# Expert routing and row placement: running fill folded into the count matmuls, page openings by rounding, weight normalisation moved to one pass after the bodies

A Trainium2 kernel in raw Bass, reviewed for correctness before it was run.

## The reference

~~~python
import numpy as np
import jax
import jax.numpy as jnp
def _softmax(x, axis=-1):
    return jax.nn.softmax(x, axis=axis)
def _gelu(x):
    return jax.nn.gelu(x, approximate=True)
def _silu(x):
    return jax.nn.silu(x)
def _sigmoid(x):
    return jax.nn.sigmoid(x)
def _layernorm(x, axis=-1, eps=1e-05):
    m = jnp.mean(x, axis=axis, keepdims=True)
    v = jnp.var(x, axis=axis, keepdims=True)
    return (x - m) / jnp.sqrt(v + eps)
def _scatter_add(tgt, idx, src, axis=0):
    return tgt.at[idx].add(src)
def _segment_sum(src, seg, n):
    return jax.ops.segment_sum(src, seg, n)
kernel_name = 'mk_xattn_ffn_d1_seqx_r8_1ece05'
def setup_inputs(seed: int=0):
    np.random.seed(seed)
    _w = jnp.asarray
    def _rec_inputs():
        import jax
        import jax.numpy as jnp
        _rk = jax.random.key(seed)
        x = 7.22e-05 + 1 * jax.random.normal(jax.random.fold_in(_rk, 1), (16, 256, 128), jnp.float32)
        _lenS = 256 - jax.random.randint(jax.random.fold_in(_rk, 7), (16,), 0, max(1, 256 // 4) + 1, jnp.int32)
        _lenS2 = 64 - jax.random.randint(jax.random.fold_in(_rk, 8), (16,), 0, max(1, 64 // 4) + 1, jnp.int32)
        _ctx_768P = jax.random.normal(jax.random.fold_in(_rk, 11), (16, 16, 96), jnp.float32)
        _ctx_768c = jax.random.dirichlet(jax.random.fold_in(_rk, 511), 0.3 * jnp.ones((16,), jnp.float32), (16, 64))
        _ctx_768t = jnp.einsum('bsk,bkd->bsd', _ctx_768c, _ctx_768P)
        _ctx_768t = _ctx_768t * jax.lax.rsqrt(jnp.mean(jnp.square(_ctx_768t)) + 1e-12) * 0.953939
        ctx_768 = -0.000191848 + 0.999787 * (_ctx_768t + 0.3 * jax.random.normal(jax.random.fold_in(_rk, 611), (16, 64, 96), jnp.float32))
        return (x, ctx_768)
    x, ctx_768 = _rec_inputs()
    def _L0_xattn_setup():
        import math
        import jax, jax.numpy as jnp
        import numpy as np
        B, SQ, SKV = (4, 256, 256)
        D_EMBED, D_CROSS, D_ATT, N_HEADS = (128, 96, 128, 16)
        D_HEAD = D_ATT // N_HEADS
        def _split_heads(t):
            b, s, _ = t.shape
            return t.reshape(b, s, N_HEADS, D_HEAD).transpose(0, 2, 1, 3)
        key = jax.random.key(seed)
        ks = jax.random.split(key, 10)
        s_e = 1.0 / math.sqrt(D_EMBED)
        s_c = 1.0 / math.sqrt(D_CROSS)
        s_a = 1.0 / math.sqrt(D_ATT)
        return {'x': jax.random.normal(ks[0], (B, SQ, D_EMBED), jnp.float32), 'y': jax.random.normal(ks[1], (B, SKV, D_CROSS), jnp.float32), 'Wq': jax.random.normal(ks[2], (D_EMBED, D_ATT), jnp.float32) * s_e, 'bq': jax.random.normal(ks[3], (D_ATT,), jnp.float32) * 0.01, 'Wk': jax.random.normal(ks[4], (D_CROSS, D_ATT), jnp.float32) * s_c, 'bk': jax.random.normal(ks[5], (D_ATT,), jnp.float32) * 0.01, 'Wv': jax.random.normal(ks[6], (D_CROSS, D_ATT), jnp.float32) * s_c, 'bv': jax.random.normal(ks[7], (D_ATT,), jnp.float32) * 0.01, 'Wo': jax.random.normal(ks[8], (D_ATT, D_EMBED), jnp.float32) * s_a, 'bo': jax.random.normal(ks[9], (D_EMBED,), jnp.float32) * 0.01}
    _L0_xattn_all = _L0_xattn_setup()
    _L0_xattn_in = {k: v for k, v in _L0_xattn_all.items() if k in ('Wq', 'bq', 'Wk', 'bk', 'Wv', 'bv', 'Wo', 'bo')}
    del _L0_xattn_all
    def _L0_ffn_setup():
        import jax, jax.numpy as jnp
        import numpy as np
        from jax import lax
        HIDDEN = 128
        INTER = 64
        E = 64
        K = 6
        G = 8
        TG = 4
        NSH = 2
        ISH = INTER * NSH
        def _moe_forward(hidden_states, gate_w, gate_bias, eg_w, eu_w, ed_w, sg_w, su_w, sd_w):
            B, S, H = hidden_states.shape
            x = hidden_states.reshape(-1, H)
            T = x.shape[0]
            shared = jax.nn.silu(x @ sg_w.T) * (x @ su_w.T) @ sd_w.T
            logits = x @ gate_w.T
            scores = jax.nn.sigmoid(logits) + gate_bias
            group_scores = scores.reshape(T, G, E // G).max(axis=-1)
            _, sel_groups = lax.top_k(group_scores, TG)
            group_mask = jnp.zeros((T, G), scores.dtype).at[jnp.arange(T)[:, None], sel_groups].set(1.0)
            mask = jnp.repeat(group_mask, E // G, axis=1)
            masked_scores = scores * mask
            topk_w, topk_i = lax.top_k(masked_scores, K)
            topk_w = topk_w / (topk_w.sum(axis=-1, keepdims=True) + 1e-08)
            comb = jnp.zeros((T, E), x.dtype).at[jnp.arange(T)[:, None], topk_i].add(topk_w)
            h = jax.nn.silu(jnp.einsum('th,eih->eti', x, eg_w)) * jnp.einsum('th,eih->eti', x, eu_w)
            routed = jnp.einsum('eti,ehi,te->th', h, ed_w, comb)
            return (shared + routed).reshape(B, S, H)
        key = jax.random.key(seed)
        ks = jax.random.split(key, 9)
        s = 0.02
        return {'hidden_states': jax.random.normal(ks[0], (1, 128, HIDDEN), jnp.float32), 'gate_w': jax.random.normal(ks[1], (E, HIDDEN), jnp.float32) * s, 'gate_bias': jnp.zeros((E,), jnp.float32), 'eg_w': jax.random.normal(ks[2], (E, INTER, HIDDEN), jnp.float32) * s, 'eu_w': jax.random.normal(ks[3], (E, INTER, HIDDEN), jnp.float32) * s, 'ed_w': jax.random.normal(ks[4], (E, HIDDEN, INTER), jnp.float32) * s, 'sg_w': jax.random.normal(ks[5], (ISH, HIDDEN), jnp.float32) * s, 'su_w': jax.random.normal(ks[6], (ISH, HIDDEN), jnp.float32) * s, 'sd_w': jax.random.normal(ks[7], (HIDDEN, ISH), jnp.float32) * s}
    _L0_ffn_all = _L0_ffn_setup()
    _L0_ffn_in = {k: v for k, v in _L0_ffn_all.items() if k in ('gate_w', 'gate_bias', 'eg_w', 'eu_w', 'ed_w', 'sg_w', 'su_w', 'sd_w')}
    del _L0_ffn_all
    return {'x': x, 'ctx_768': ctx_768, 'L0_xattn_Wq': _L0_xattn_in['Wq'], 'L0_xattn_bq': _L0_xattn_in['bq'], 'L0_xattn_Wk': _L0_xattn_in['Wk'], 'L0_xattn_bk': _L0_xattn_in['bk'], 'L0_xattn_Wv': _L0_xattn_in['Wv'], 'L0_xattn_bv': _L0_xattn_in['bv'], 'L0_xattn_Wo': _L0_xattn_in['Wo'], 'L0_xattn_bo': _L0_xattn_in['bo'], 'L0_ffn_gate_w': _L0_ffn_in['gate_w'], 'L0_ffn_gate_bias': _L0_ffn_in['gate_bias'], 'L0_ffn_eg_w': _L0_ffn_in['eg_w'], 'L0_ffn_eu_w': _L0_ffn_in['eu_w'], 'L0_ffn_ed_w': _L0_ffn_in['ed_w'], 'L0_ffn_sg_w': _L0_ffn_in['sg_w'], 'L0_ffn_su_w': _L0_ffn_in['su_w'], 'L0_ffn_sd_w': _L0_ffn_in['sd_w']}
def reference(x, ctx_768, L0_xattn_Wq, L0_xattn_bq, L0_xattn_Wk, L0_xattn_bk, L0_xattn_Wv, L0_xattn_bv, L0_xattn_Wo, L0_xattn_bo, L0_ffn_gate_w, L0_ffn_gate_bias, L0_ffn_eg_w, L0_ffn_eu_w, L0_ffn_ed_w, L0_ffn_sg_w, L0_ffn_su_w, L0_ffn_sd_w):
    import jax
    import jax.numpy as jnp
    def _L0_xattn_ref(x, y, Wq, bq, Wk, bk, Wv, bv, Wo, bo):
        import math
        import jax, jax.numpy as jnp
        import numpy as np
        B, SQ, SKV = (4, 256, 256)
        D_EMBED, D_CROSS, D_ATT, N_HEADS = (128, 96, 128, 16)
        D_HEAD = D_ATT // N_HEADS
        def _split_heads(t):
            b, s, _ = t.shape
            return t.reshape(b, s, N_HEADS, D_HEAD).transpose(0, 2, 1, 3)
        q = _split_heads(x @ Wq + bq)
        k = _split_heads(y @ Wk + bk)
        v = _split_heads(y @ Wv + bv)
        scale = 1.0 / math.sqrt(D_HEAD)
        scores = jnp.einsum('bhqd,bhkd->bhqk', q, k) * scale
        weights = jax.nn.softmax(scores, axis=-1)
        out = jnp.einsum('bhqk,bhkd->bhqd', weights, v)
        out = out.transpose(0, 2, 1, 3).reshape(x.shape[0], x.shape[1], D_ATT)
        return out @ Wo + bo
    def _L0_ffn_ref(hidden_states, gate_w, gate_bias, eg_w, eu_w, ed_w, sg_w, su_w, sd_w):
        import jax, jax.numpy as jnp
        import numpy as np
        from jax import lax
        HIDDEN = 128
        INTER = 64
        E = 64
        K = 6
        G = 8
        TG = 4
        NSH = 2
        ISH = INTER * NSH
        def _moe_forward(hidden_states, gate_w, gate_bias, eg_w, eu_w, ed_w, sg_w, su_w, sd_w):
            B, S, H = hidden_states.shape
            x = hidden_states.reshape(-1, H)
            T = x.shape[0]
            shared = jax.nn.silu(x @ sg_w.T) * (x @ su_w.T) @ sd_w.T
            logits = x @ gate_w.T
            scores = jax.nn.sigmoid(logits) + gate_bias
            group_scores = scores.reshape(T, G, E // G).max(axis=-1)
            _, sel_groups = lax.top_k(group_scores, TG)
            group_mask = jnp.zeros((T, G), scores.dtype).at[jnp.arange(T)[:, None], sel_groups].set(1.0)
            mask = jnp.repeat(group_mask, E // G, axis=1)
            masked_scores = scores * mask
            topk_w, topk_i = lax.top_k(masked_scores, K)
            topk_w = topk_w / (topk_w.sum(axis=-1, keepdims=True) + 1e-08)
            comb = jnp.zeros((T, E), x.dtype).at[jnp.arange(T)[:, None], topk_i].add(topk_w)
            h = jax.nn.silu(jnp.einsum('th,eih->eti', x, eg_w)) * jnp.einsum('th,eih->eti', x, eu_w)
            routed = jnp.einsum('eti,ehi,te->th', h, ed_w, comb)
            return (shared + routed).reshape(B, S, H)
        return _moe_forward(hidden_states, gate_w, gate_bias, eg_w, eu_w, ed_w, sg_w, su_w, sd_w)
    x = x + _L0_xattn_ref(_layernorm(x, axis=-1), ctx_768, L0_xattn_Wq, L0_xattn_bq, L0_xattn_Wk, L0_xattn_bk, L0_xattn_Wv, L0_xattn_bv, L0_xattn_Wo, L0_xattn_bo)
    x = x + _L0_ffn_ref(_layernorm(x, axis=-1), L0_ffn_gate_w, L0_ffn_gate_bias, L0_ffn_eg_w, L0_ffn_eu_w, L0_ffn_ed_w, L0_ffn_sg_w, L0_ffn_su_w, L0_ffn_sd_w)
    return x
_drawn_inputs = setup_inputs
def setup_inputs(seed=0):
    import zlib
    import numpy as np
    out = dict(_drawn_inputs(seed))
    spreads = {'L0_ffn_gate_bias': (0.0, 0.8)}
    factors = {'L0_xattn_bq': 8.0,
     'L0_xattn_bk': 8.0,
     'L0_xattn_bv': 6.351,
     'L0_xattn_bo': 5.77,
     'L0_ffn_gate_w': 8.0,
     'L0_ffn_eg_w': 8.0,
     'L0_ffn_eu_w': 8.0,
     'L0_ffn_ed_w': 8.0,
     'L0_ffn_sg_w': 8.0,
     'L0_ffn_su_w': 8.0,
     'L0_ffn_sd_w': 8.0}
    for name, (base, spread) in spreads.items():
        noise = np.random.default_rng([zlib.crc32(name.encode()), seed]).standard_normal(out[name].shape)
        drawn = base * np.exp(spread * noise) if base else spread * noise
        out[name] = jnp.asarray(drawn.astype(out[name].dtype))
    for name, factor in factors.items():
        out[name] = (out[name] * factor).astype(out[name].dtype)
    return out
~~~

## The kernel before

This version passed the check below.

Parts that the change does not touch are left out, as marked.

~~~python
from contextlib import ExitStack
import numpy as np
import concourse.bass as bass
from concourse import mybir
F32 = mybir.dt.float32
BF16 = mybir.dt.bfloat16
I32 = mybir.dt.int32
U32 = mybir.dt.uint32
ALU = mybir.AluOpType
ACT = mybir.ActivationFunctionType
AX = mybir.AxisListType
P = 128
B = 16
TPB = 2
TOK = TPB * P
KV = 64
D = 128
DC = 96
NH = 16
DH = D // NH
HP = NH // 2
VW = 32
PARTS = 3
BIAS_STEPS = 1 + PARTS ** 2
RG = 4
HR = NH // RG
CHUNK = 2 * TOK
E = 64
INTER = 64
G = 8
TOPK = 6
QUAD = 4
SLOTS = 4
YS_SLOTS = 4
U = P // 2
MOST_OPENED = TOK // U
HALVES = P // U
PAGES = (2 * E + B * TOK * TOPK // U) // HALVES
SPLIT = B - 4
SPLIT_UNITS = E + SPLIT * TOK * TOPK // U
NQ = PAGES // QUAD
OLD_PAGES = SPLIT_UNITS // HALVES
NEW_PAGES = PAGES - OLD_PAGES
HELD = E // (HALVES * QUAD)
SPLIT_QUAD = SPLIT_UNITS // HALVES // QUAD
UNIT_TILES = (SPLIT_UNITS - E + P - 1) // P
CODES = HALVES * P // (HALVES * QUAD)
FILL = B * TOK * TOPK // P // B
OLD_FILLS = 1 + OLD_PAGES // FILL
FILLS = OLD_FILLS + 1 + NEW_PAGES // FILL
FIRST_SUM = (E // HALVES + FILL) // QUAD + 4
STORE_BEHIND = SLOTS + 2
FIRST_STORE = FIRST_SUM + 2 * TPB + STORE_BEHIND
GATHERS_A_QUAD = TOPK // 2
FIRST_BEAT = FIRST_SUM - 6
LANDED_AT = FIRST_SUM - 3
MOST_A_QUAD = 4
SHARED_FIRST = 2
CODES_AT = 2
SHARED_AT = FIRST_SUM - 3
SCALE = 1.0 / float(np.sqrt(DH))
EPS = 1e-5
BIG = 3.0e38
TAKEN = -1.0e38
ROUTE_STEPS = 18
PLACE_STEPS = 19
VBUFS = 3
X_PIECES = ((0, 1), (1, 2), (2, 4), (4, 8), (8, 12), (12, 16))
CTX_PIECES = ((0, 1), (1, 2), (2, 6), (6, 16))
UPFRONT = 5
MADE = 9
XN2_SLOTS = 6
A_BATCH = TPB * TOPK
SENT_A_TURN = 10
HELD_BACK = 5
def build(nc, x, ctx_cols, wq, bq, wk, bk, wv, bv, wo, bo, gate_cols, gate_bias, expert_gu, expert_d, shared_gu, shared_d, out, old_pages, new_pages, old_results, new_results):
    with ExitStack() as ctx:
        def sb(name, shape, dt=F32):
            return ctx.enter_context(nc.sbuf_tensor(name, shape, dt))
        def ps(name, cols):
            return ctx.enter_context(nc.psum_tensor(name, [P, cols], F32))
        def sem(name):
            return ctx.enter_context(nc.semaphore(name))
# ... lines 84 to 146 left out
        o_t = sb("o_t", [P, TOK])
        xn2 = [sb(f"xn2_{i}", [P, TPB, D]) for i in range(XN2_SLOTS)]
        sig = sb("sig", [P, TPB, E])
        score = sb("score", [P, TPB, E])
        grp = sb("grp", [P, TPB, G + 4])
        grp_top = sb("grp_top", [P, TPB, 8])
        grp_rep = sb("grp_rep", [P, TPB, G + 4])
        msk = sb("msk", [P, TPB, E + 2])
        msk_rep = sb("msk_rep", [P, TPB, E + 2])
        top = sb("top", [P, TPB, 8])
        top_at = sb("top_at", [P, TPB, 8], U32)
        wsum = sb("wsum", [P, TPB])
        weight = sb("weight", [P, B * TPB, TOPK])
        chosen = sb("chosen", [P, TPB, E], BF16)
        ranks = sb("ranks", [P, TPB + 1, E])
        fill = sb("fill", [P, E])
        base2 = sb("base2", [P, E])
        next_page = sb("next_page", [P, B, E])
        first_page = sb("first_page", [P, 1])
        rank = sb("rank", [P, TPB, E])
        filled_to = sb("filled_to", [P, E])
        full = sb("full", [P, E])
        opens = sb("opens", [P, E])
        first = sb("first", [P, E])
        jump = sb("jump", [P, E])
        jumped = sb("jumped", [P, TPB, E])
        row = sb("row", [P, TPB, E])
        move = sb("move", [P, E])
        iota_h = sb("iota_h", [P, E], BF16)
        expert_h = sb("expert_h", [P, TPB, TOPK], BF16)
        is_expert = sb("is_expert", [P, TPB, TOPK, E], BF16)
        picked = sb("picked", [P, TPB, TOPK, E])
        place_i = sb("place_i", [P, B * TPB, TOPK], I32)
        pg_all = sb("pg", [P, SLOTS * QUAD, D])
        pg = [pg_all[:, j * QUAD:(j + 1) * QUAD, :] for j in range(SLOTS)]
        ones_e = sb("ones_e", [P, E])
        unit = sb("unit", [P, UNIT_TILES])
        at_or_under = sb("at_or_under", [P, SPLIT, E], BF16)
        opened_by = sb("opened_by", [P, UNIT_TILES + 1])
# ... lines 186 to 215 left out
        scores_done, mx_done, mxt_done, less_ready = sem("scores_done"), sem("mx_done"), sem("mxt_done"), sem("less_ready")
        masks_made = sem("masks_made")
        chunk_done, p_ready, pv_done = sem("chunk_done"), sem("p_ready"), sem("pv_done")
        raw_ready, back_done = sem("raw_ready"), sem("back_done")
        rsum_done, o_ready, ot_done, ot_ready = sem("rsum_done"), sem("o_ready"), sem("ot_done"), sem("ot_ready")
        wo_done, x2_done = sem("wo_done"), sem("x2_done")
        xn2_ready, x2t_done, x2t_ready = sem("xn2_ready"), sem("x2t_done"), sem("x2t_ready")
        logit_done, sig_ready, route, chosen_ready = sem("logit_done"), sem("sig_ready"), sem("route"), sem("chosen_ready")
        ranks_done, ranks_ready, placed = sem("ranks_done"), sem("ranks_ready"), sem("placed")
        place_ready, digits_made, counted, codes_done, codes_ready = sem("place_ready"), sem("digits_made"), sem("counted"), sem("codes_done"), sem("codes_ready")
        scattered = [sem(f"scattered{i}") for i in range(XN2_SLOTS)]
        page_in = [sem(f"page_in{j}") for j in range(SLOTS)]
        y_out = [sem(f"y_out{j}") for j in range(SLOTS)]
        pxt_done, pxt_ready, gu_done, act_ready, h_ready = sem("pxt_done"), sem("pxt_ready"), sem("gu_done"), sem("act_ready"), sem("h_ready")
        y_done, y_ready, h_zeroed = sem("y_done"), sem("y_ready"), sem("h_zeroed")
        gu_lower, gu_upper, d_lower, d_upper = sem("gu_lower"), sem("gu_upper"), sem("d_lower"), sem("d_upper")
        sh_in, sh_silu, sh_ready, sh_done, sh_added = sem("sh_in"), sem("sh_silu"), sem("sh_ready"), sem("sh_done"), sem("sh_added")
        sh_bank = (bank_r, bank_w)
        fresh = sem("fresh")
# ... lines 235 to 248 left out
        def fills_before(b):
            if b < SPLIT:
                return 1 + (pages_before(b) - OLD_PAGES % FILL + FILL - 1) // FILL
            return OLD_FILLS + 1 + (pages_before(b) - OLD_PAGES - NEW_PAGES % FILL + FILL - 1) // FILL
        def quad_in(both, q):
            new = q >= SPLIT_QUAD
            at = q - SPLIT_QUAD if new else q
# ... lines 256 to 276 left out
        FIRST_BODY, BODIES_END = -3, B + 3
# ... lines 278 to 281 left out
        def _(sp):
# ... lines 283 to 288 left out
            def load_experts(w):
# ... lines 290 to 292 left out
                last = w == B - 1
                sp.dma_start(w_d[INTER:2 * INTER, 4 * w:4 * w + 4 - last, :], expert_d[:, 4 * w + 1:4 * w + 5 - last, :]).then_inc(experts_in, 16)
                if last:
                    sp.dma_start(w_d[INTER:2 * INTER, E - 1:E, :], expert_d[:, 0:1, :]).then_inc(experts_in, 16)
# ... lines 297 to 361 left out
        def _(pool):
# ... lines 363 to 374 left out
            pool.memset(minus_half[:, :], -0.5).then_inc(made, 1)
            pool.memset(grp[:, :, G:], BIG).then_inc(made, 1)
            pool.memset(msk[:, :, E:], BIG).then_inc(made, 1)
            pool.wait_ge(zeroed, 3)
            pool.affine_select(out=before[:, :], in_=before[:, :], compare_op=ALU.is_ge, fill=0.0, base=-1,
                               pattern=[[1, P]], channel_multiplier=-1).then_inc(made, 1)
            pool.iota(iota_e[:, :], [[1, E]], base=0, channel_multiplier=0,
                      allow_small_or_imprecise_dtypes=True).then_inc(made, 1)
            pool.iota(base2[:, :], [[U, E]], base=U, channel_multiplier=0,
                      allow_small_or_imprecise_dtypes=True).then_inc(made, 1)
            pool.iota(unit[:, :], [[P, UNIT_TILES]], base=E, channel_multiplier=1,
                      allow_small_or_imprecise_dtypes=True).then_inc(made, 1)
            for i in range(VBUFS):
                pool.memset(v_s[i][:, :, :], 0.0).then_inc(values_zeroed, 1)
# ... lines 389 to 397 left out
            def scatter(n, t, k):
                if t == 0 and k == 0:
                    pool.wait_ge(place_ready, n + 1)
                    pool.wait_ge(xn2_ready, TPB * (n + 1))
                    pool.wait_ge(prefilled, 16 * fills_before(n))
                pool.indirect_dma_start(out=(new_pages if n >= SPLIT else old_pages)[:, :], out_offset=bass.IndirectOffsetOnAxis(
                    ap=place_i[:, TPB * n + t, k:k + 1], axis=0), in_=xn2[n % XN2_SLOTS][:, t, :],
                    in_offset=None).then_inc(scattered[n % XN2_SLOTS], 16)
            def sent_by(b):
                return max(0, SENT_A_TURN * (b - 2) - HELD_BACK)
# ... lines 408 to 474 left out
        def _(act):
# ... lines 476 to 592 left out
            def fetch_gu_upper(q):
                act.wait_ge(codes_ready, 1)
                v = nc.values_load(code_of(q, 1), engines=(mybir.EngineType.Activation,), min_val=0,
                                   max_val=E ** QUAD - 1,
# ... lines 597 to 638 left out
        def _(dve):
# ... lines 640 to 647 left out
            for g in range(QUAD):
                if g == 0:
                    dve.tensor_copy(digits[:, :, :], digit_at[:, :, 0, :]).then_inc(digits_made, 1)
                else:
                    dve.wait_ge(digits_made, g)
                    dve.scalar_tensor_tensor(out=digits[:, :, :], in0=digit_at[:, :, g, :], scalar=float(E ** g), in1=digits[:, :, :],
                                             op0=ALU.mult, op1=ALU.add).then_inc(digits_made, 1)
            for j in range(2):
                dve.memset(h_t[j][:, :, :, :], 0.0).then_inc(h_zeroed, 1)
# ... lines 657 to 661 left out
            for u in range(2):
                dve.tensor_reduce(mask_r[:, 2 * u:2 * u + 2], head_mask[:, :].rearrange("p (r u v) -> p u v r", r=RG, u=2)[:, 1 - u, :, :],
                                  AX.X, ALU.add).then_inc(masks_made, 1)
            dve.wait_ge(masks_made, 2)
            for u in range(2):
# ... lines 667 to 678 left out
            def maxima(b, j):
                dve.tensor_reduce(minus_max[:, j, :].rearrange("p (r u s) -> p r u s", r=RG, u=2)[:, :, :, 0:2],
                                  bank_s[:, :].rearrange("p (r t u v k) -> p r t u v k", r=RG, t=TPB, u=2, k=KV)[:, :, j, :, :, :], AX.X,
                                  ALU.max, negate=True).then_inc(mx_done, 1)
            def routing(n, fillers):
                at = {}
                def chained(name, ins):
                    at[name] = len(at) + 1
                    ins.then_inc(route, 1)
                def after(name):
                    dve.wait_ge(route, n * ROUTE_STEPS + at[name])
                def filler():
                    if fillers:
# ... lines 692 to 709 left out
                    after(("kept", t))
                    chained(("masked", t), dve.scalar_tensor_tensor(
                        out=msk[:, t, 0:E].rearrange("p (g e) -> p g e", g=G),
                        in0=grp_rep[:, t, 0:G].unsqueeze(2).to_broadcast([P, G, E // G]), scalar=TAKEN,
                        in1=score[:, t, :].rearrange("p (g e) -> p g e", g=G), op0=ALU.is_lt, op1=ALU.mult))
                filler()
                after(("masked", 1))
                filler()
                for t in range(TPB):
                    chained(("top", t), dve.max(top[:, t, :], msk[:, t, :]))
                after(("top", 1))
                chained("sum", dve.tensor_reduce(wsum[:, :], top[:, :, 8 - TOPK:8], AX.X, ALU.add))
                for t in range(TPB):
                    chained(("chosen", t), dve.match_replace(msk_rep[:, t, :], top[:, t, :], msk[:, t, :], -BIG))
                    chained(("index", t), dve.max_index(top_at[:, t, :], top[:, t, :], msk[:, t, :]))
                after("sum")
                chained("divisor", dve.tensor_scalar(wsum[:, :], wsum[:, :], 1e-8, None, ALU.add))
                after(("chosen", 1))
                dve.tensor_scalar(chosen[:, :, :], msk_rep[:, :, 0:E], TAKEN, None, ALU.is_lt).then_inc(chosen_ready, 1)
                after("divisor")
                chained("factor", dve.reciprocal(wsum[:, :], wsum[:, :]))
                after("factor")
                chained("weight", dve.tensor_tensor(weight[:, TPB * n:TPB * (n + 1), :], top[:, :, 8 - TOPK:8],
                                                    wsum[:, :].unsqueeze(2).to_broadcast([P, TPB, TOPK]), ALU.mult))
                assert len(at) == ROUTE_STEPS
            places_at = {}
            def place_step(n, name, ins):
                places_at.setdefault(name, len(places_at) + 1)
                ins.then_inc(placed, 1)
            def after_place_step(n, name):
                dve.wait_ge(placed, PLACE_STEPS * n + places_at[name])
            nothing = lambda: None
            def find_rows(n, midway):
                chained = lambda name, ins: place_step(n, name, ins)
                after = lambda name: after_place_step(n, name)
                both = lambda t: t[:, :].unsqueeze(1).to_broadcast([P, TPB, E])
                dve.wait_ge(ranks_ready, n + 1)
                if n > 0:
                    dve.wait_ge(placed, PLACE_STEPS * n)
                if n == SPLIT:
                    dve.memset(fill[:, :], 0.0).then_inc(fresh, 1)
                    dve.tensor_scalar(base2[:, :], iota_e[:, :], 1.0, float(U), ALU.add, ALU.mult).then_inc(fresh, 1)
                    dve.wait_ge(fresh, 2)
                chained("filled_to", dve.tensor_tensor(filled_to[:, :], ranks[:, TPB, :], fill[:, :], ALU.add))
                chained("rank", dve.tensor_tensor(rank[:, :, :], ranks[:, 0:TPB, :], both(fill), ALU.add))
                chained("expert", dve.tensor_copy(expert_h[:, :, :], top_at[:, :, 8 - TOPK:8]))
                after("filled_to")
                chained("full", dve.tensor_scalar(full[:, :], filled_to[:, :], float(U), None, ALU.is_gt))
                after("rank")
                chained("row_here", dve.scalar_tensor_tensor(out=row[:, :, :], in0=rank[:, :, :], scalar=-float(U),
                                                             in1=both(base2), op0=ALU.add, op1=ALU.add))
                after("full")
                more = full
                for m in range(2, MOST_OPENED + 1):
                    chained(("opens", m), dve.scalar_tensor_tensor(out=opens[:, :], in0=filled_to[:, :], scalar=float(m * U),
                                                                   in1=more[:, :], op0=ALU.is_gt, op1=ALU.add))
                    more = opens
                    after(("opens", m))
                last_page = first_page[:, :] if n in (0, SPLIT) else next_page[:, n - 1, E - 1:E]
                chained("pages", dve.tensor_tensor_scan(next_page[:, n, :], opens[:, :], zeros[:, :], last_page, ALU.add, ALU.add))
                chained("fill", dve.scalar_tensor_tensor(out=fill[:, :], in0=opens[:, :], scalar=-float(U),
                                                         in1=filled_to[:, :], op0=ALU.mult, op1=ALU.add))
                midway()
                after("pages")
                chained("first", dve.tensor_tensor(first[:, :], next_page[:, n, :], opens[:, :], ALU.subtract))
                experts = lambda t: t.unsqueeze(3).to_broadcast([P, TPB, TOPK, E])
                chained("is_expert", dve.tensor_tensor(
                    is_expert[:, :, :, :], iota_h[:, :].unsqueeze(1).unsqueeze(1).to_broadcast([P, TPB, TOPK, E]),
                    experts(expert_h[:, :, :]), ALU.is_equal))
                after("first")
                chained("jump", dve.scalar_tensor_tensor(out=jump[:, :], in0=first[:, :], scalar=float(U),
                                                         in1=base2[:, :], op0=ALU.mult, op1=ALU.subtract))
                chained("on", dve.scalar_tensor_tensor(out=base2[:, :], in0=opens[:, :], scalar=float(U), in1=base2[:, :],
                                                       op0=ALU.mult, op1=ALU.add))
                after("jump")
                chained("jumped", dve.scalar_tensor_tensor(out=jumped[:, :, :], in0=rank[:, :, :], scalar=float(U),
                                                           in1=both(jump), op0=ALU.is_ge, op1=ALU.mult))
                chained("move", dve.tensor_tensor(move[:, :], jump[:, :], full[:, :], ALU.mult))
                after("jumped")
                chained("row", dve.tensor_tensor(row[:, :, :], row[:, :, :], jumped[:, :, :], ALU.add))
                after("move")
                chained("base2", dve.tensor_tensor(base2[:, :], base2[:, :], move[:, :], ALU.add))
            def pick_rows(n):
                after_place_step(n, "row")
                if n > 0:
                    dve.wait_ge(place_ready, n)
                place_step(n, "pick", dve.tensor_tensor(picked[:, :, :, :], is_expert[:, :, :, :],
                                                        row[:, :, :].unsqueeze(2).to_broadcast([P, TPB, TOPK, E]), ALU.mult))
                assert len(places_at) == PLACE_STEPS
            def places_to_int(n):
                after_place_step(n, "pick")
                with nc.allow_low_precision(reason="one row of at most 2 ** 15 and zeros are exact in float32"):
                    dve.tensor_reduce(place_i[:, TPB * n:TPB * (n + 1), :], picked[:, :, :, :], AX.X, ALU.add).then_inc(place_ready, 1)
            pv = bank_o[:, :].rearrange("p (a e) -> p a e", e=VW)[:, :, 0:2 * (DH + 1)].rearrange("p a (v e) -> p a v e", e=DH + 1)
            def sum_inverse(b):
                dve.wait_ge(back_done, b + 1)
                dve.reciprocal(rsum[:, :].rearrange("p (a v) -> p a v", v=2), pv[:, :, :, DH]).then_inc(rsum_done, 1)
            def divide_by_sum(b):
                dve.wait_ge(rsum_done, b + 1)
                dve.tensor_tensor(o_s[:, :, :].rearrange("p (a v) d -> p a v d", v=2), pv[:, :, :, 0:DH],
                                  rsum[:, :].rearrange("p (a v) -> p a v", v=2).unsqueeze(3).to_broadcast([P, TPB * HP, 2, DH]),
                                  ALU.mult).then_inc(o_ready, 1)
            def add_attention(b):
                dve.wait_ge(wo_done, b + 1)
                xt = xb[:, bass.ds(TPB * b, TPB), :]
                dve.tensor_tensor(xt, bank_o[:, TOK:2 * TOK].rearrange("p (t h) -> p t h", h=D), xt, ALU.add).then_inc(x2_done, 1)
            def residual_stats(n):
                for t in range(TPB):
# ... lines 818 to 825 left out
            def deviations(b):
# ... lines 827 to 831 left out
                if b > FIRST_BODY:
                    dve.wait_ge(rstd_done, b + 3)
                dve.tensor_scalar(ve[:, part], mv[:, part, 1], EPS, None, ALU.add).then_inc(ve_done, 1)
            def shifts(b):
                part = norms(b)
                dve.wait_ge(rstd_done, b + 4)
                dve.scalar_tensor_tensor(out=nmr[b % 2][:, part], in0=mv[:, part, 0], scalar=-1.0, in1=rstd[b % 2][:, part],
                                         op0=ALU.mult, op1=ALU.mult).then_inc(nmr_done, 1)
            def both_maxima(b):
                dve.wait_ge(scores_done, b + 1)
                for j in range(TPB):
                    maxima(b, j)
            def less_max(b):
                dve.wait_ge(mxt_done, b + 1)
                for u in range(2):
                    dve.scalar_tensor_tensor(out=q_less[u][:, :], in0=bank_s[:, RG * CHUNK - TOK:], scalar=half_mask[:, u:u + 1],
                                             in1=q_t[b % 2][:, :], op0=ALU.mult, op1=ALU.add).then_inc(less_ready, 1)
            def places_first(b):
                shifts(b)
# ... lines 851 to 916 left out
            dve.scalar_tensor_tensor(out=bkm_s[:, :], in0=mask_r[:, :], scalar=bk_s[:, 0:1], in1=below[:, :],
                                     op0=ALU.mult, op1=ALU.add).then_inc(dve_made, 1)
            body(FIRST_BODY + 1)
            dve.wait_ge(out_in, 48)
            dve.tensor_scalar(bv_rep[:, :], wo_s[:, :], 0.0, bv_s[:, 0:1], ALU.mult, ALU.add).then_inc(bvrep_ready, 1)
            body(FIRST_BODY + 2)
            dve.wait_ge(bias_done, 1)
            dve.tensor_tensor(bias_s[:, :].rearrange("p (t h) -> p t h", h=D), bank_o[:, 0:TPB * D].rearrange("p (t h) -> p t h", h=D),
                              bo_s[:, :].unsqueeze(1).to_broadcast([P, TPB, D]), ALU.add).then_inc(bias_part, 1)
            dve.wait_ge(bias_part, 1)
            steps = 1
# ... lines 928 to 935 left out
                    rows = slice(g * VW, (g + 1) * VW)
                    dve.tensor_tensor(bias_rest[rows, :], left[rows, :], bias_h[rows, :], ALU.subtract).then_inc(bias_part, 1)
                    steps += 1
                dve.wait_ge(bias_part, steps)
                left = bias_rest
            dve.wait_ge(gate_in, 32)
            dve.tensor_scalar(gb_half[:, :], gb_s[:, :], 0.5, None, ALU.add)
            for b in range(FIRST_BODY + 3, BODIES_END):
                body(b)
            def count_units():
                for c in range(UNIT_TILES + 1):
                    batches, tile = (slice(0, SPLIT), c) if c < UNIT_TILES else (slice(SPLIT, B), 0)
                    size = batches.stop - batches.start
                    if c > 0:
                        dve.wait_ge(counted, 2 * c)
                    dve.scalar_tensor_tensor(out=at_or_under[:, 0:size, :], in0=next_page[:, batches, :], scalar=unit[:, tile:tile + 1],
                                             in1=ones_e[:, :].unsqueeze(1).to_broadcast([P, size, E]), op0=ALU.is_le, op1=ALU.mult,
                                             accum_out=opened_by[:, c:c + 1]).then_inc(counted, 1)
                    dve.wait_ge(counted, 2 * c + 1)
                    dve.scalar_tensor_tensor(out=at_or_under[:, 0:1, 0:size].rearrange("p a b -> p (a b)"), in0=next_page[:, batches, E - 1],
                                             scalar=unit[:, tile:tile + 1], in1=ones_e[:, 0:size], op0=ALU.is_le, op1=ALU.mult,
                                             accum_out=batches_by[:, c:c + 1]).then_inc(counted, 1)
                dve.wait_ge(counted, 2 * (UNIT_TILES + 1))
                dve.scalar_tensor_tensor(out=unit_expert[:, :], in0=batches_by[:, :], scalar=-float(E), in1=opened_by[:, :],
                                         op0=ALU.mult, op1=ALU.add).then_inc(counted, 1)
            def keep_codes():
                dve.wait_ge(codes_done, 1)
                dve.tensor_copy(codes[:, :], bank_w[0:1, 0:(UNIT_TILES + 1) * CODES]).then_inc(codes_ready, 1)
            lower_experts = {}
            def fetch_gu_lower(q):
                dve.wait_ge(codes_ready, 1)
                v = nc.values_load(code_of(q, 0), engines=(mybir.EngineType.DVE,), min_val=0,
                                   max_val=E ** QUAD - 1,
# ... lines 969 to 976 left out
                if q >= 3:
                    dve.wait_ge(y_done, q - 2)
                for g, e in enumerate(lower_experts.pop(q)):
                    copied = dve.tensor_copy(d_now[q % 3][0:INTER, g, :],
                                             w_d[0:INTER, bass.ds(e, 1), :].rearrange("p e h -> p (e h)"))
                copied.then_inc(d_lower, 1)
            def combine(n):
                dve.wait_ge(ys_in[n % YS_SLOTS], 16 * TOPK * (n // YS_SLOTS + 1))
                dve.wait_ge(sh_added, n // TPB + 1)
                xt = xb[:, n, :]
                for k in range(TOPK):
                    if k > 0:
                        dve.wait_ge(added, (TOPK - 1) * n + k)
                    part = dve.scalar_tensor_tensor(out=xt, in0=ys[n % YS_SLOTS][:, k, :], scalar=weight[:, n, k:k + 1], in1=xt,
                                                    op0=ALU.mult, op1=ALU.add)
                    part.then_inc(added if k < TOPK - 1 else summed, 1)
            def combine_next(q):
                n, odd = divmod(q - FIRST_SUM, 2)
                if n >= 0 and not odd:
                    combine(n)
            def quad(q):
# ... lines 998 to 1000 left out
                for h in range(HALVES):
                    dve.tensor_tensor(h_t[q % 2][h * INTER:(h + 1) * INTER, :, h, :],
                                      gu_ps[q % 2][INTER:2 * INTER, :].rearrange("p (g h t) -> p g h t", g=QUAD, h=HALVES)[:, :, h, :],
                                      s_act[:, :, h, :], ALU.mult).then_inc(h_ready, 1)
                if q == 0:
                    for b in range(SHARED_FIRST):
                        shared_sum(b)
                    count_units()
                if q == CODES_AT + 1:
                    keep_codes()
                if q + 2 < NQ and held(q + 2) is None:
                    fetch_gu_lower(q + 2)
                    fetch_d_lower(q + 2)
                b, odd = shared_of(q)
                if b is not None:
                    shared_sum(b) if odd else shared_product(b)
                combine_next(q)
            def shared_product(b):
                dve.wait_ge(sh_silu, b + 1)
                if b >= 2:
                    dve.wait_ge(sh_done, b - 1)
                dve.tensor_tensor(sh_h[b % 2][:, :], sh_bank[b % 2][:, TOK:2 * TOK], sh_act[b % 2][:, :],
                                  ALU.mult).then_inc(sh_ready, 1)
            def shared_sum(b):
                dve.wait_ge(sh_done, b + 1)
                xt = xb[:, bass.ds(TPB * b, TPB), :]
                dve.tensor_tensor(xt, sh_bank[b % 2][:, 0:TOK].rearrange("p (t h) -> p t h", h=D), xt, ALU.add).then_inc(sh_added, 1)
            dve.wait_ge(route, ROUTE_STEPS * B)
            dve.wait_ge(placed, PLACE_STEPS * B)
            dve.wait_ge(experts_in, 48 * B + 16)
            for b in range(SHARED_FIRST):
# ... lines 1032 to 1037 left out
        def _(pe):
            def transposes(outs, ins, done):
                for o, i in zip(outs, ins):
                    k = i.shape[0]
                    last = pe.transpose(o, i, ident[0:k, 0:k])
                last.then_inc(done, 1)
            def mm(dst, w, v):
                return pe.matmul(dst, w, v, start=True, stop=True)
            def transpose_x(n):
# ... lines 1047 to 1052 left out
            def project(n):
# ... lines 1054 to 1060 left out
                mm(bank_q[:, TOK:TOK + KV], wk_s[:, :], ctx_t[:, n, 0:KV])
                mm(bank_q[:, TOK + KV:TOK + KV + D], ctx_t[:, n, :], wv_s[:, :]).then_inc(qkv_done, 1)
            def transpose_x2(n):
                pe.wait_ge(xn2_ready, TPB * (n + 1))
                pe.wait_ge(ranks_ready, n)
                transposes([bank_r[:, t * P:(t + 1) * P] for t in range(TPB)], [xn2[n % XN2_SLOTS][:, t, :] for t in range(TPB)], x2t_done)
            def logits(n):
                pe.wait_ge(x2t_ready, n + 1)
                if n == 0:
                    pe.wait_ge(gate_in, 32)
                for t in range(TPB):
                    last = mm(bank_r[:, TOK + t * E:TOK + (t + 1) * E], x_all[:, n * TOK + t * P:n * TOK + (t + 1) * P], gw_t[:, :])
                last.then_inc(logit_done, 1)
            def count_choosers(n):
                pe.wait_ge(chosen_ready, n + 1)
                mm(bank_r[:, 0:E], before_h[:, :], chosen[:, 0, :])
                pe.matmul(bank_r[:, E:2 * E], before_h[:, :], chosen[:, 1, :], start=True, stop=False)
                pe.matmul(bank_r[:, E:2 * E], ones_h[:, :], chosen[:, 0, :], start=False, stop=True)
                pe.matmul(bank_r[:, 2 * E:3 * E], ones_h[:, :], chosen[:, 0, :], start=True, stop=False)
                pe.matmul(bank_r[:, 2 * E:3 * E], ones_h[:, :], chosen[:, 1, :], start=False, stop=True).then_inc(ranks_done, 1)
            def scores(b):
                pe.wait_ge(q_ready, b + 1)
                pe.wait_ge(kexp_ready, HR * (b + 1))
                if b > 0:
                    pe.wait_ge(p_ready, RG * b)
                for j in range(TPB):
                    for r in range(RG):
                        rows = slice(r * VW, (r + 1) * VW)
                        last = mm(chunk[r][:, j * TOK:(j + 1) * TOK], q_t[b % 2][rows, j * P:(j + 1) * P], k_exp[b % 2][rows, :])
                last.then_inc(scores_done, 1)
            def transpose_max(b):
                pe.wait_ge(mx_done, TPB * (b + 1))
# ... lines 1093 to 1105 left out
            def values(b):
# ... lines 1107 to 1112 left out
                for a in range(HP):
                    j, half = a % RG, a // RG
                    last = mm(bank_o[j * VW:(j + 1) * VW, half * TOK:(half + 1) * TOK], v_s[b % VBUFS][:, a, :],
                              p_t[:, a // 2, (1 - a % 2) * TOK:(2 - a % 2) * TOK])
                last.then_inc(pv_done, 1)
            def transpose_back(b):
                pe.wait_ge(raw_ready, b + 1)
# ... lines 1120 to 1126 left out
            def out_projection(b):
# ... lines 1128 to 1130 left out
                for t in range(TPB):
                    last = pe.matmul(bank_o[:, TOK + t * D:TOK + (t + 1) * D], o_t[:, t * P:(t + 1) * P], wo_s[:, :],
                                     start=False, stop=t == TPB - 1)
                last.then_inc(wo_done, 1)
            def filling_body(b):
                values(b - 1)
# ... lines 1137 to 1180 left out
            for t in range(TPB):
                last = mm(bank_o[:, t * D:(t + 1) * D], bv_rep[:, :], wo_s[:, :])
            last.then_inc(bias_done, 1)
            pe.wait_ge(dve_made, 2)
            for b in range(FIRST_BODY + 2, BODIES_END):
# ... lines 1186 to 1191 left out
            def gate_up(q):
# ... lines 1193 to 1197 left out
                for u in range(HALVES * QUAD):
                    g, h = divmod(u, HALVES)
                    gu = gu_now[q % 2][:, g, h, :] if first is None else w_gu[:, first + u, :]
                    last = mm(gu_ps[q % 2][:, u * U:(u + 1) * U], gu, pxt[q % 2][:, u * U:(u + 1) * U])
                last.then_inc(gu_done, 1)
            def down(q):
                pe.wait_ge(h_ready, HALVES * (q + 1))
# ... lines 1205 to 1210 left out
                for g in range(QUAD):
                    d = d_now[q % 3][:, g, :] if first is None else w_d[:, first + HALVES * g, :]
                    last = mm(y_ps[q % 2][:, g * D:(g + 1) * D], h_t[q % 2][:, g, :, :].rearrange("p h t -> p (h t)"), d)
                last.then_inc(y_done, 1)
            def shared_gate_up(b):
                cols = slice(b * TOK, (b + 1) * TOK)
                if b >= 2:
                    pe.wait_ge(sh_added, b - 1)
                    pe.wait_ge(codes_ready, 1)
                mm(sh_bank[b % 2][:, 0:TOK], sg_t[:, :], x_all[:, cols])
                mm(sh_bank[b % 2][:, TOK:2 * TOK], su_t[:, :], x_all[:, cols]).then_inc(sh_in, 1)
            def shared_down(b):
                pe.wait_ge(sh_ready, b + 1)
# ... lines 1224 to 1226 left out
            def pack_codes():
                pe.wait_ge(counted, 2 * (UNIT_TILES + 1) + 1)
                pe.wait_ge(sh_added, SHARED_FIRST)
                pe.wait_ge(digits_made, QUAD)
                for c in range(UNIT_TILES + 1):
                    last = mm(bank_w[0:1, c * CODES:(c + 1) * CODES], unit_expert[:, c:c + 1], digits[:, :, :].rearrange("p q h -> p (q h)"))
                last.then_inc(codes_done, 1)
            pe.wait_ge(p_ready, RG * B)
            pe.wait_ge(x2_done, B)
# ... lines 1236 to 1260 left out
INPUTS = ["x", "ctx_768", "L0_xattn_Wq", "L0_xattn_bq", "L0_xattn_Wk", "L0_xattn_bk", "L0_xattn_Wv", "L0_xattn_bv",
          "L0_xattn_Wo", "L0_xattn_bo", "L0_ffn_gate_w", "L0_ffn_gate_bias", "L0_ffn_eg_w", "L0_ffn_eu_w",
          "L0_ffn_ed_w", "L0_ffn_sg_w", "L0_ffn_su_w", "L0_ffn_sd_w"]
def kernel(**inputs):
# ... lines 1265 to 1277 left out
    for name, a in layouts.items():
        a = np.ascontiguousarray(a)
        arrays[f"in_{name}"] = a
        args.append(nc.dram_tensor(f"in_{name}", a.shape, mybir.dt.from_np(a.dtype), kind="ExternalInput").ap())
    args.append(nc.dram_tensor("out_x", (B, TOK, D), F32, kind="ExternalOutput").ap())
    args += [nc.dram_tensor(f"{age}_{what}", (n * P, D), F32, kind="Internal").ap()
# ... lines 1284 to 1287 left out
~~~

## The change

The change shortens the vector engine's chain of dependent steps for each batch. The running fill of each expert's open page becomes a bf16 row that TensorE adds into the rank counts, so `rank` and `filled_to` are plain views of `ranks`. The number of pages opened comes from one affine step and one round-to-integer step in place of a chain of compares. The top-6 values of all batches are kept, and their weights are normalised once, before the first combine.

~~~diff
--- before.py
+++ after.py
@@ -32,9 +32,10 @@
 QUAD = 4
 SLOTS = 4
 YS_SLOTS = 4
 U = P // 2
-MOST_OPENED = TOK // U
+OPEN_SLOPE, OPEN_SHIFT, WHOLE = 0.01558, 0.499, 1.5 * 2 ** 23
+assert all(round(OPEN_SLOPE * f - OPEN_SHIFT) == max(f - 1, 0) // U for f in range(U + TOK + 1))
 HALVES = P // U
 PAGES = (2 * E + B * TOK * TOPK // U) // HALVES
 SPLIT = B - 4
 SPLIT_UNITS = E + SPLIT * TOK * TOPK // U
@@ -61,10 +62,11 @@
 SCALE = 1.0 / float(np.sqrt(DH))
 EPS = 1e-5
 BIG = 3.0e38
 TAKEN = -1.0e38
-ROUTE_STEPS = 18
-PLACE_STEPS = 19
+ROUTE_STEPS = 14
+PLACE_STEPS = 14
+FILL_STEP = 5
 VBUFS = 3
 X_PIECES = ((0, 1), (1, 2), (2, 4), (4, 8), (8, 12), (12, 16))
 CTX_PIECES = ((0, 1), (1, 2), (2, 6), (6, 16))
 UPFRONT = 5
@@ -152,29 +154,27 @@
         grp_top = sb("grp_top", [P, TPB, 8])
         grp_rep = sb("grp_rep", [P, TPB, G + 4])
         msk = sb("msk", [P, TPB, E + 2])
         msk_rep = sb("msk_rep", [P, TPB, E + 2])
-        top = sb("top", [P, TPB, 8])
+        top = sb("top", [P, B * TPB, 8])
         top_at = sb("top_at", [P, TPB, 8], U32)
-        wsum = sb("wsum", [P, TPB])
+        wsum = sb("wsum", [P, B * TPB])
         weight = sb("weight", [P, B * TPB, TOPK])
         chosen = sb("chosen", [P, TPB, E], BF16)
         ranks = sb("ranks", [P, TPB + 1, E])
-        fill = sb("fill", [P, E])
+        fill = sb("fill", [P, E], BF16)
         base2 = sb("base2", [P, E])
         next_page = sb("next_page", [P, B, E])
         first_page = sb("first_page", [P, 1])
-        rank = sb("rank", [P, TPB, E])
-        filled_to = sb("filled_to", [P, E])
-        full = sb("full", [P, E])
+        rank, filled_to = ranks[:, 0:TPB, :], ranks[:, TPB, :]
+        opens_to = sb("opens_to", [P, E])
         opens = sb("opens", [P, E])
         first = sb("first", [P, E])
         jump = sb("jump", [P, E])
         jumped = sb("jumped", [P, TPB, E])
         row = sb("row", [P, TPB, E])
         move = sb("move", [P, E])
         iota_h = sb("iota_h", [P, E], BF16)
-        expert_h = sb("expert_h", [P, TPB, TOPK], BF16)
         is_expert = sb("is_expert", [P, TPB, TOPK, E], BF16)
         picked = sb("picked", [P, TPB, TOPK, E])
         place_i = sb("place_i", [P, B * TPB, TOPK], I32)
         pg_all = sb("pg", [P, SLOTS * QUAD, D])
@@ -221,9 +221,9 @@
         wo_done, x2_done = sem("wo_done"), sem("x2_done")
         xn2_ready, x2t_done, x2t_ready = sem("xn2_ready"), sem("x2t_done"), sem("x2t_ready")
         logit_done, sig_ready, route, chosen_ready = sem("logit_done"), sem("sig_ready"), sem("route"), sem("chosen_ready")
         ranks_done, ranks_ready, placed = sem("ranks_done"), sem("ranks_ready"), sem("placed")
-        place_ready, digits_made, counted, codes_done, codes_ready = sem("place_ready"), sem("digits_made"), sem("counted"), sem("codes_done"), sem("codes_ready")
+        place_ready, digits_made, counted, weighed, codes_done, codes_ready = sem("place_ready"), sem("digits_made"), sem("counted"), sem("weighed"), sem("codes_done"), sem("codes_ready")
         scattered = [sem(f"scattered{i}") for i in range(XN2_SLOTS)]
         page_in = [sem(f"page_in{j}") for j in range(SLOTS)]
         y_out = [sem(f"y_out{j}") for j in range(SLOTS)]
         pxt_done, pxt_ready, gu_done, act_ready, h_ready = sem("pxt_done"), sem("pxt_ready"), sem("gu_done"), sem("act_ready"), sem("h_ready")
@@ -715,23 +715,15 @@
                 filler()
                 after(("masked", 1))
                 filler()
                 for t in range(TPB):
-                    chained(("top", t), dve.max(top[:, t, :], msk[:, t, :]))
+                    chained(("top", t), dve.max(top[:, TPB * n + t, :], msk[:, t, :]))
                 after(("top", 1))
-                chained("sum", dve.tensor_reduce(wsum[:, :], top[:, :, 8 - TOPK:8], AX.X, ALU.add))
                 for t in range(TPB):
-                    chained(("chosen", t), dve.match_replace(msk_rep[:, t, :], top[:, t, :], msk[:, t, :], -BIG))
-                    chained(("index", t), dve.max_index(top_at[:, t, :], top[:, t, :], msk[:, t, :]))
-                after("sum")
-                chained("divisor", dve.tensor_scalar(wsum[:, :], wsum[:, :], 1e-8, None, ALU.add))
+                    chained(("chosen", t), dve.match_replace(msk_rep[:, t, :], top[:, TPB * n + t, :], msk[:, t, :], -BIG))
+                    chained(("index", t), dve.max_index(top_at[:, t, :], top[:, TPB * n + t, :], msk[:, t, :]))
                 after(("chosen", 1))
                 dve.tensor_scalar(chosen[:, :, :], msk_rep[:, :, 0:E], TAKEN, None, ALU.is_lt).then_inc(chosen_ready, 1)
-                after("divisor")
-                chained("factor", dve.reciprocal(wsum[:, :], wsum[:, :]))
-                after("factor")
-                chained("weight", dve.tensor_tensor(weight[:, TPB * n:TPB * (n + 1), :], top[:, :, 8 - TOPK:8],
-                                                    wsum[:, :].unsqueeze(2).to_broadcast([P, TPB, TOPK]), ALU.mult))
                 assert len(at) == ROUTE_STEPS
             places_at = {}
             def place_step(n, name, ins):
                 places_at.setdefault(name, len(places_at) + 1)
@@ -746,46 +738,41 @@
                 dve.wait_ge(ranks_ready, n + 1)
                 if n > 0:
                     dve.wait_ge(placed, PLACE_STEPS * n)
                 if n == SPLIT:
-                    dve.memset(fill[:, :], 0.0).then_inc(fresh, 1)
                     dve.tensor_scalar(base2[:, :], iota_e[:, :], 1.0, float(U), ALU.add, ALU.mult).then_inc(fresh, 1)
-                    dve.wait_ge(fresh, 2)
-                chained("filled_to", dve.tensor_tensor(filled_to[:, :], ranks[:, TPB, :], fill[:, :], ALU.add))
-                chained("rank", dve.tensor_tensor(rank[:, :, :], ranks[:, 0:TPB, :], both(fill), ALU.add))
-                chained("expert", dve.tensor_copy(expert_h[:, :, :], top_at[:, :, 8 - TOPK:8]))
-                after("filled_to")
-                chained("full", dve.tensor_scalar(full[:, :], filled_to[:, :], float(U), None, ALU.is_gt))
-                after("rank")
+                    dve.wait_ge(fresh, 1)
+                chained("pages_to", dve.tensor_scalar(opens_to[:, :], filled_to, OPEN_SLOPE, -OPEN_SHIFT, ALU.mult, ALU.add))
                 chained("row_here", dve.scalar_tensor_tensor(out=row[:, :, :], in0=rank[:, :, :], scalar=-float(U),
                                                              in1=both(base2), op0=ALU.add, op1=ALU.add))
-                after("full")
-                more = full
-                for m in range(2, MOST_OPENED + 1):
-                    chained(("opens", m), dve.scalar_tensor_tensor(out=opens[:, :], in0=filled_to[:, :], scalar=float(m * U),
-                                                                   in1=more[:, :], op0=ALU.is_gt, op1=ALU.add))
-                    more = opens
-                    after(("opens", m))
+                after("pages_to")
+                chained("opens", dve.tensor_scalar(opens[:, :], opens_to[:, :], WHOLE, -WHOLE, ALU.add, ALU.add))
+                after("opens")
                 last_page = first_page[:, :] if n in (0, SPLIT) else next_page[:, n - 1, E - 1:E]
                 chained("pages", dve.tensor_tensor_scan(next_page[:, n, :], opens[:, :], zeros[:, :], last_page, ALU.add, ALU.add))
-                chained("fill", dve.scalar_tensor_tensor(out=fill[:, :], in0=opens[:, :], scalar=-float(U),
-                                                         in1=filled_to[:, :], op0=ALU.mult, op1=ALU.add))
+                if n == SPLIT - 1:
+                    chained("fill", dve.memset(fill[:, :], 0.0))
+                else:
+                    chained("fill", dve.scalar_tensor_tensor(out=fill[:, :], in0=opens[:, :], scalar=-float(U),
+                                                             in1=filled_to, op0=ALU.mult, op1=ALU.add))
+                assert places_at["fill"] == FILL_STEP
                 midway()
                 after("pages")
                 chained("first", dve.tensor_tensor(first[:, :], next_page[:, n, :], opens[:, :], ALU.subtract))
                 experts = lambda t: t.unsqueeze(3).to_broadcast([P, TPB, TOPK, E])
                 chained("is_expert", dve.tensor_tensor(
                     is_expert[:, :, :, :], iota_h[:, :].unsqueeze(1).unsqueeze(1).to_broadcast([P, TPB, TOPK, E]),
-                    experts(expert_h[:, :, :]), ALU.is_equal))
+                    experts(top_at[:, :, 8 - TOPK:8]), ALU.is_equal))
                 after("first")
                 chained("jump", dve.scalar_tensor_tensor(out=jump[:, :], in0=first[:, :], scalar=float(U),
                                                          in1=base2[:, :], op0=ALU.mult, op1=ALU.subtract))
                 chained("on", dve.scalar_tensor_tensor(out=base2[:, :], in0=opens[:, :], scalar=float(U), in1=base2[:, :],
                                                        op0=ALU.mult, op1=ALU.add))
                 after("jump")
                 chained("jumped", dve.scalar_tensor_tensor(out=jumped[:, :, :], in0=rank[:, :, :], scalar=float(U),
                                                            in1=both(jump), op0=ALU.is_ge, op1=ALU.mult))
-                chained("move", dve.tensor_tensor(move[:, :], jump[:, :], full[:, :], ALU.mult))
+                chained("move", dve.scalar_tensor_tensor(out=move[:, :], in0=opens[:, :], scalar=0.0, in1=jump[:, :],
+                                                         op0=ALU.is_gt, op1=ALU.mult))
                 after("jumped")
                 chained("row", dve.tensor_tensor(row[:, :, :], row[:, :, :], jumped[:, :, :], ALU.add))
                 after("move")
                 chained("base2", dve.tensor_tensor(base2[:, :], base2[:, :], move[:, :], ALU.add))
@@ -941,8 +928,17 @@
             dve.wait_ge(gate_in, 32)
             dve.tensor_scalar(gb_half[:, :], gb_s[:, :], 0.5, None, ALU.add)
             for b in range(FIRST_BODY + 3, BODIES_END):
                 body(b)
+            def make_weights():
+                dve.tensor_reduce(wsum[:, :], top[:, :, 8 - TOPK:8], AX.X, ALU.add).then_inc(weighed, 1)
+                dve.wait_ge(weighed, 1)
+                dve.tensor_scalar(wsum[:, :], wsum[:, :], 1e-8, None, ALU.add).then_inc(weighed, 1)
+                dve.wait_ge(weighed, 2)
+                dve.reciprocal(wsum[:, :], wsum[:, :]).then_inc(weighed, 1)
+                dve.wait_ge(weighed, 3)
+                dve.tensor_tensor(weight[:, :, :], top[:, :, 8 - TOPK:8], wsum[:, :].unsqueeze(2).to_broadcast([P, B * TPB, TOPK]),
+                                  ALU.mult).then_inc(weighed, 1)
             def count_units():
                 for c in range(UNIT_TILES + 1):
                     batches, tile = (slice(0, SPLIT), c) if c < UNIT_TILES else (slice(SPLIT, B), 0)
                     size = batches.stop - batches.start
@@ -982,8 +978,9 @@
                 copied.then_inc(d_lower, 1)
             def combine(n):
                 dve.wait_ge(ys_in[n % YS_SLOTS], 16 * TOPK * (n // YS_SLOTS + 1))
                 dve.wait_ge(sh_added, n // TPB + 1)
+                dve.wait_ge(weighed, 4)
                 xt = xb[:, n, :]
                 for k in range(TOPK):
                     if k > 0:
                         dve.wait_ge(added, (TOPK - 1) * n + k)
@@ -1007,8 +1004,9 @@
                         shared_sum(b)
                     count_units()
                 if q == CODES_AT + 1:
                     keep_codes()
+                    make_weights()
                 if q + 2 < NQ and held(q + 2) is None:
                     fetch_gu_lower(q + 2)
                     fetch_d_lower(q + 2)
                 b, odd = shared_of(q)
@@ -1071,14 +1069,18 @@
                 for t in range(TPB):
                     last = mm(bank_r[:, TOK + t * E:TOK + (t + 1) * E], x_all[:, n * TOK + t * P:n * TOK + (t + 1) * P], gw_t[:, :])
                 last.then_inc(logit_done, 1)
             def count_choosers(n):
+                if n > 0:
+                    pe.wait_ge(placed, PLACE_STEPS * (n - 1) + FILL_STEP)
                 pe.wait_ge(chosen_ready, n + 1)
-                mm(bank_r[:, 0:E], before_h[:, :], chosen[:, 0, :])
-                pe.matmul(bank_r[:, E:2 * E], before_h[:, :], chosen[:, 1, :], start=True, stop=False)
-                pe.matmul(bank_r[:, E:2 * E], ones_h[:, :], chosen[:, 0, :], start=False, stop=True)
-                pe.matmul(bank_r[:, 2 * E:3 * E], ones_h[:, :], chosen[:, 0, :], start=True, stop=False)
-                pe.matmul(bank_r[:, 2 * E:3 * E], ones_h[:, :], chosen[:, 1, :], start=False, stop=True).then_inc(ranks_done, 1)
+                counts = (((before_h, 0),), ((before_h, 1), (ones_h, 0)), ((ones_h, 0), (ones_h, 1)))
+                for a, terms in enumerate(counts):
+                    cols = bank_r[:, a * E:(a + 1) * E]
+                    pe.matmul(cols, row_h[0:VW, :], fill[0:VW, :], start=True, stop=False)
+                    for i, (earlier, t) in enumerate(terms):
+                        last = pe.matmul(cols, earlier[:, :], chosen[:, t, :], start=False, stop=i == len(terms) - 1)
+                last.then_inc(ranks_done, 1)
             def scores(b):
                 pe.wait_ge(q_ready, b + 1)
                 pe.wait_ge(kexp_ready, HR * (b + 1))
                 if b > 0:
~~~

## The check

The check is the build for the chip, then a run in the instruction-level simulator with its race detector on. The run must end, and the outputs must be finite and agree with the reference within bounds. The ways it can end:

A. it passes
B. a data race: two accesses to the same memory (SBUF, PSUM or DRAM) that nothing orders, a PSUM bank conflict among them
C. a semaphore race: a wait that different increments can meet, or an increment or clear that is not ordered with a wait and can change what the wait sees
D. deadlock or hang: instructions wait on each other for ever, whether the build finds the cycle, the simulator stops, or the run times out
E. NaN or inf turns up in an output or on the way
F. wrong values: finite, but they differ from the reference by more than the check allows
G. a read of memory that was never written or still holds another tile's data, or an access out of bounds
H. the build refuses the kernel: no space, an operand or instruction that the hardware rules do not allow, or a check of the builder such as low-precision accumulation
I. the chip stops the program with an error

## The review, before the run

**Lifetime of `ranks` (least trust).** `rank` used to be a private copy. Now "jumped", step 10, still reads `ranks[:, 0:TPB, :]`, while the evacuation of the next batch overwrites it. That evacuation lies in code left out.
- It follows `ranks_done`, and the matmuls behind that wait for `chosen_ready`, n + 1.
- So the question is whether `find_rows(n-1)` runs before the `chosen` write of batch n in the vector queue.
- In the passing version the `expert` copy of n-1 had to precede `("index", t)` of n, or `top_at` would already have been overwritten.
- Every visible `filler()` call also precedes `("top", t)`. Only a `midway` that contained the next routing would break this, and routing has its own filler mechanism.
- The same order holds for `is_expert`, which now reads `top_at` directly, and there `after("jump")` makes VectorE wait past that read before it overwrites `top_at`.

**`fill`, DVE to PE.**
- Read after write: PE waits `placed >= PLACE_STEPS * (n - 1) + FILL_STEP`. The steps are pages_to 1, row_here 2, opens 3, pages 4, fill 5, and an assert pins this.
- Write after read: `find_rows(n)` waits `ranks_ready, n + 1`, which follows PE's read.
- Batch 0 needs the initial memset. It is hidden, and `chosen_ready` carries it to PE.
- At the split, the reset moves to step 5 of batch SPLIT-1. PE therefore reads zeros for batch SPLIT, and `fresh` now needs only 1.

**Deadlock.** The new PE wait is for a step that already precedes `chosen` of batch n in DVE order, so it adds no cycle.

**Counts.**
- Routing loses sum, divisor, factor and weight: 18 - 4 = 14.
- Placement is the five steps above plus first, is_expert, jump, on, jumped, move, row, base2 and pick, which makes 14.
- Both totals are asserted, and the final waits use the constants.
- `weighed` gets four increments, and `combine` waits for 4. `make_weights` runs at q = 3, while FIRST_SUM = (32 + 12) // 4 + 4 = 15.

**Vector read after write.**
- `opens` waits for pages_to; pages and fill wait for opens.
- move reads `jump` after `after("jump")`; the base2 update waits for move.
- `row_here` is safe through `placed >= PLACE_STEPS * n`, or through `fresh` at the split.
- `make_weights` waits between its stages.

**Rounding.**
- For f = 64k+1 the value is k - 0.48342 - 0.00288k. For f = 64(k+1) it is k + 0.49812 - 0.00288k.
- For k up to 4 both lie inside k ± 0.5, with at least about 0.0019 to spare. f = 0 gives -0.499, which rounds to 0.
- At 1.5·2^23 the fp32 spacing is 1, so adding and subtracting `WHOLE` rounds to an integer. This needs fp32 between the two ops; the Trainium skill's VectorE page gives fp32 compute.
- `opens > 0` equals the old `full`.

**Count matmuls.**
- `row_h` is hidden. BIAS_STEPS = 1 + 9 and the `VW` row groups of `bias_h` suggest a bf16 selector whose 32-row group sums to one, so the product is `fill` on every partition.
- `fill` is an integer of at most 64, exact in bf16.
- The three groups run one after another. Each `start=True` clears written bits only after the previous group is complete, which agrees with the skill's PSUM page.
- K = 32 with 128 outputs already occurs in `scores`.
- `chosen_ready` still guards the earlier readers of `bank_r`.

**Shapes, dtypes, space.**
- `top_at[:, :, 2:8]` broadcast over E is three free dims, as `picked` already used.
- uint32 against bf16 in `is_equal` is new; the vector engine converts integers, and indices up to 63 are exact.
- bf16 output from `scalar_tensor_tensor` already exists in `at_or_under`.
- SBUF grows by roughly 160 bytes per partition.

Chances: A 84, B 5, C 1, D 2, E 1, F 3, G 1, H 3, I 0.

Forecast: A.

## The result

The version passed the check. It also gave the right result on a Trainium2 chip.

## Which parts matter

Each of these was run through the same check:

- the change without its part at lines 986 to 1080 (from `xt = xb[:, n, :]`) of the kernel before: failed with a data race ("RaceCondition: Single-core race (core 0) / WRITE(old_pages) without proper synchronization with prior op WRITE(old_pages) that updates scattered0 to 144, but this WRITE only waited on scattered0 >= 0. Both are SDMA packets (numbered per (queue, engine) ring, over the whole run, in the order their producers registered them): prior is packet #8 on SWDGE queue 0 (qPoolDynamic) engine 4; current is packet #12 on SWDGE queue 0 (qPoolDynamic) engine 0: different SDMA engines of one queue, and nothing but a waited semaphore orders packets across engines. Remedy")

## Why

**The carried fill decides where rows go.** The run with a part left out supports this. Without the edits to `combine`, `quad` and `count_choosers`, the matmuls count only the current batch, while `rank` and `filled_to` are already plain views of `ranks` and nothing else adds `fill`.

Batch 0 is unharmed if `fill` starts at zero; that first write is not printed. In batch 1 an expert's ranks start at 0 again over its open page, so rows filled by batch 0 are named a second time.

`scatter` waits for `place_ready`, `xn2_ready` and `prefilled`, and has no wait of its own for a scatter of an earlier batch. The reuse of an `xn2` slot could order batches `XN2_SLOTS` apart, in lines not printed; neighbouring batches are kept apart by distinct rows. Wrong row numbers therefore appear first as "WRITE(old_pages) without proper synchronization".

The message fits. The value 144 is nine increments of 16, and packet #8 counted from zero is the ninth. Packet #12 is then the thirteenth, the first of batch 1, since `A_BATCH` is 12. This reading assumes one packet per scatter in each ring. With the part in place the detector found no such repeat.

**`fill` between VectorE and TensorE.** `pe.wait_ge(placed, PLACE_STEPS * (n - 1) + FILL_STEP)` waits for the last update. Step 5 is "fill", held by `assert places_at["fill"] == FILL_STEP`. The overwrite comes only after `dve.wait_ge(ranks_ready, n + 1)`, which the count matmuls must precede. A `FILL_STEP` of 4 would be stopped by the assert.

**No cycle.** In the earlier kernel the `expert` copy of batch n - 1 had to precede `("index", t)` of batch n, because `top_at` has one buffer. No callback stood between that copy and "fill". So in VectorE's order "fill" of n - 1 also precedes the `chosen` write of n. The new wait asks for nothing later than the `chosen_ready` wait below it.

**The split.** SPLIT is 12. Batch 11 resets `fill` at placed step 14 * 11 + 5 = 159, the value TensorE waits for at batch 12. A reset left at the start of `find_rows(12)` would come after TensorE had read the old fill (not run).

**Lifetimes.** "jumped" reads `ranks` and "is_expert" reads `top_at`, both later than the private copies did. They are safe if VectorE issues the rest of `find_rows(n-1)` before `routing(n)` writes `top_at` and `chosen`: its `after("jump")` wait covers the read of `top_at` on the same engine, and the evacuation that rewrites `ranks`, in lines left out, has to follow the count matmuls of batch n, which wait for `chosen_ready`. The order of bodies is in lines left out; the pass supports it.

**Rounding.** At f = 64 the affine value is 0.49812, 0.0019 below a half; the tightest case is f = 0, where -0.499 lies 0.001 inside minus a half. Values under 6 in fp32 err far less than that. The assert covers every f from 0 to 320, though in Python's double precision. `fill` stays between 0 and 64 and is exact in bf16.

**PSUM groups.** The three groups share `bank_r`. As the Trainium skill's "PSUM — Partial Sum Buffer" says, a group's first matmul clears the written bits over the whole bank on its quadrants, data untouched. Each group here finishes before the next starts. Interleaving them would have lost partial sums (not run).

**Weights.** `make_weights` runs at q = 3, after `dve.wait_ge(route, ROUTE_STEPS * B)` has covered every `top` write. The first `combine` is at q = 15, with `dve.wait_ge(weighed, 4)` against four increments.

**Not settled.** The left-out run removed several edits at once. It shows that the fill must reach the counts; it does not test the `FILL_STEP` wait or the `weighed` wait alone. `row_h` is built in lines not printed; the right result implies that its 32 rows sum to one.

## On a chip

A simulator pass alone leaves open whether the chip keeps fp32 between the two adds of `WHOLE` and compares the uint32 `top_at` with the bf16 iota as the simulator does. The Trainium skill's VectorE page gives fp32 internal compute with integer operands converted, and the version gave the right result on a Trainium2 chip, which closes this for the inputs of that run. Other inputs and any gain in speed are not shown.

## The review in hindsight

The forecast was right. What decided it was following `fill` in both directions: the `FILL_STEP` wait for TensorE's read, `ranks_ready` for the overwrite, and the reset moved to batch SPLIT-1. Counting the 14 steps by hand and working the rounding margins, about 0.0019 for f of 1 and more and 0.001 at f = 0, closed the numeric doubts.

One real gap remains. The review never looked at `scatter`, where scatters of neighbouring batches have no wait between them and rely on distinct rows. It therefore treated the fill arithmetic as a question of values only, while the run with a part left out shows that an error there can appear first as a data race on `old_pages`. The three waits printed in `scatter` would have shown this.

The deadlock line was also short: it claimed that the step precedes `chosen` without joining it to the `expert` argument above it, which proves it.

## What to carry to other kernels

When a running offset moves from one engine to another, check the wait before the read, the wait before the overwrite, and the trip on which the offset is reset. When scatters of different trips have no wait between them, their safety is the index arithmetic, so trace that arithmetic as a synchronisation argument: here losing the carried offset was reported as a race between two writes, before any comparison of values. When a private copy becomes a view of a shared buffer, find its last reader again and what holds back the next writer.
